# A change to a kernel

A Trainium2 kernel in raw Bass. Each change is traced through the code before it is run; then its result is given, and at the end why.

## The inputs

The reference program's inputs, by name, type and shape:

~~~text
L0_attn_x: float32 [8, 256, 256]
L0_attn_Wq: float32 [256, 2048]
L0_attn_Wk: float32 [256, 512]
L0_attn_Wv: float32 [256, 512]
L0_attn_Wo: float32 [2048, 256]
L0_attn_gq: float32 [128]
L0_attn_gk: float32 [128]
L0_ffn_gate_w: float32 [8, 256]
L0_ffn_w1: float32 [8, 176, 256]
L0_ffn_w2: float32 [8, 256, 176]
L0_ffn_w3: float32 [8, 176, 256]
L0_ffn_sw1: float32 [176, 256]
L0_ffn_sw2: float32 [256, 176]
L0_ffn_sw3: float32 [176, 256]
L0_ffn_expert_bias: float32 [8]
L0_c: float32 [8, 256]
L0_wmod: float32 [256, 1536]
L1_attn_w_q: float32 [128, 256]
L1_attn_w_k: float32 [128, 256]
L1_attn_w_v: float32 [128, 256]
L1_attn_w_o: float32 [256, 128]
L1_attn_gate: float32 [1]
L1_attn_M: float32 [128, 128]
L1_attn_z: float32 [128]
L1_ffn_norm_w: float32 [256]
L1_ffn_gate_w: float32 [16, 256]
L1_ffn_gate_b: float32 [16]
L1_ffn_w1: float32 [16, 512, 256]
L1_ffn_b1: float32 [16, 512]
L1_ffn_w2: float32 [16, 256, 256]
L1_ffn_b2: float32 [16, 256]
L1_c: float32 [8, 256]
L1_wmod: float32 [256, 1536]
~~~

## The kernel

This version passes the check below. Parts that the changes do not touch are left out, as marked.

~~~python
import numpy as np
import concourse.bass as bass
from concourse import mybir
from contextlib import ExitStack
ALU = mybir.AluOpType
ACT = mybir.ActivationFunctionType
AXX = mybir.AxisListType.X
F32 = mybir.dt.float32
BF16 = mybir.dt.bfloat16
U32 = mybir.dt.uint32
I32 = mybir.dt.int32
NB, NT, NU = 8, 16, 128
EXPERTS, TOPK = (8, 16), (2, 4)
NBLK, REG, ROW = 79, 2048 + 128, 529
FIRST, PART = 22, 5
RINGS = 5, 11
PIECES, INSIDE = (range(0, 6), range(6, 11)), (range(0, 5), range(4, 8))
POOLED = (0, 6, 7)
DURING, BEHIND = {5: 0, 6: 0}, {5: -1.1, 6: 0, 7: 0}
SIGNAL = {
    stage: name
    for name, stages in {
        "kv_on_pe": "k_mm v_mm k_t", "kv_on_dve": "k_var k_n k_out", "kv_on_act": "k_sq v_out",
        "rsqrt_on_pool": "ln_rs k_rs q_rs f_rs", "norm_on_dve": "ln_var ln_x",
        "mod_on_pe": "mod_mm modc_mm", "mod_on_dve": "silu mod_out mod_clamp mod_one modc_out",
        "route_on_pe": "f_t f_gate f_rank s_mm s_t", "route_on_act": "f_sq f_src f_ht f_hb f_gb f_sig f_exp s_tanh s_at",
        "route_on_dve": "f_var f_top f_hot f_gw f_sum f_macc f_w f_pos s_act s_x",
        "dense_on_pe": "d_mm d_t d_y", "dense_on_act": "d_tanh d_at", "dense_on_dve": "d_act",
        "gain_on_pool": "f_gain f_x",
        "set_on_act": "silu_t gate_t", "set_on_dve": "b1_one gate zrow ones_v", "set_on_pool": "zeros zrow_0",
        "count_on_pe": "n_mm n_pre n_sel", "count_on_dve": "n_blk n_tab n_bi",
        "block_on_pe": "x_t h_mm y_mm", "block_on_act": "w_in x_out e_tanh", "block_on_dve": "e_a e_b e_g e_act y_out",
        "b2_on_pe": "g_t g_mm", "b2_on_dve": "g_add",
        "lin_on_pe": "qk_mm vv_mm ls_mm num o1_t wo1", "lin_on_dve": "el_min el_out ls_mask den o1", "lin_on_act": "el_exp vv_out o1_out",
        "res_on_dve": "res",
    }.items()
    for stage in stages.split()
}
ENGINE = {
    stage: (engine, float(weight))
    for engine, stages in {
        "PE": "n_mm .25 n_pre .2 n_sel .95 x_t .25 h_mm 1.8 y_mm .95 g_t .25 g_mm .95 h_t .45 k_mm 1.72 v_mm 1.72 k_t .45 mod_mm 1.72 modc_mm 3.6 f_t .45 f_gate .9 f_rank .4 s_mm 1.2 s_t .22 d_mm .3 d_t .42 d_y 2.15 "
              "p_t .33 scores .67 q_mm 1.73 q_t .45 pv .65 wo .87 qk_mm 1.73 vv_mm .87 ls_mm .65 num .56 o1_t .22 wo1 .87",
        "ACT": "w_in 1.45 x_out .38 e_tanh .43 g_out .4 h_mod 1.05 k_sq 1.6 v_out .6 f_ht .62 f_hb .62 f_sig .2 f_sq .9 f_src .9 f_gb .6 f_exp .7 s_tanh .3 s_at .38 d_tanh .35 d_at .7 "
               "silu_t .3 gate_t .2 s_exp .99 p_tout .5 q_tout .62 p_norm .82 o_out .4 el_exp .64 vv_out .4 o1_out .4",
        "DVE": "n_blk .9 n_tab 1.0 n_bi .5 e_a .65 e_b .62 e_g .43 e_act .43 y_out .5 g_add .75 silu .4 b1_one .1 gate .2 zrow .13 ones_v .06 mod_out .7 mod_clamp 1.5 mod_one .3 modc_out .3 ln_var 1.25 ln_x .76 f_var .2 f_top 1.05 f_hot .75 f_gw .5 f_sum .3 f_macc .2 f_w .9 f_pos .95 "
               "s_act .72 s_x .88 d_act .76 k_var .18 k_n .7 k_out .75 q_out .7 q_var .9 s_max .78 s_rec .18 res 1.7 el_min .7 el_out .7 ls_mask .56 den .65 o1 .7",
        "POOL": "y_add 1.87 tok .8 zeros .3 w0_in 1.6 zrow_0 .5 ln_rs .75 k_rs 1.05 q_rs 1.05 f_rs .75 q_sq 1.08 f_mul 1.3 f_add 1.3 f_gain 1.2 f_x 1.2 f_send 1.3",
        "SP": "clear 2.0 w12 1.0 xb 1.2 w2x 1.2 store .1 bc .1 mod_store .1 acc_zero 2.8 zrow_store 2.0",
    }.items()
# ... lines 51 to 57 stand in the diff
    def wait_ge(self, sem, value):
        if self.passed.get(sem.name, 0) < value:
            self.passed[sem.name] = value
            self.eng.wait_ge(sem, value)
class Chain:
    def __init__(self, sem):
        self.sem, self.n = sem, 0
    def up(self):
        self.n += 1
        return 1
class Plan:
    def __init__(self):
        self.order, self.count, self.value, self.turn, self.holder, self.at = [], {}, {}, {}, {}, {}
        self.end, self.clock, self.chains = {}, {}, []
        self.free, self.held = list(POOLED), {}
        self.end.update({("in", load): t for load, t in LANDED.items()})
    def add(self, stage, *key, slot=0, by=1, bank=None, first=False, last=False):
        k = (stage, *key)
        sem = SIGNAL.get(stage, stage), slot
        n = self.count[sem] = self.count.get(sem, 0) + by
        self.value[k] = sem, n
        if bank is not None:
            self.at[k] = bank
        if first:
            self.turn[k] = self.holder.get(bank)
        if last:
            self.holder[bank] = k
        self.order.append(k)
    def chain(self, late, steps, of=None):
        self.chains.append([late, steps, next(steps), 0.0, of])
    def allowance(self, c):
        late, of = c[2].get("late", c[0]), c[4]
        return late + (BEHIND if ("wo", NU - 1) in self.end else DURING).get(of, 0.0)
    def begin(self, c):
        late, steps, ask, ready, _ = c
        t = ready
        for k in ask.get("after", ()):
            if k not in self.end:
                return None, None
            t = max(t, self.end[k] + HOP)
        bank = ask.get("bank")
        if ask.get("first"):
            if bank is None:
                if len(self.free) <= ask.get("leave", 1):
# ... lines 102 to 113 left out
        while self.chains and (until is None or until not in self.end):
# ... lines 115 to 144 left out
def do(stage, *key, **how):
    return {"do": (stage, *key), **how}
def lay_out():
# ... lines 148 to 152 left out
    def to_h(l, b, *after):
        yield from norm(2 * l, b, *after)
        yield do("ln_x", 2 * l, b, after=[("h_t", l, b - 1)] * (b > 0) + [("res", 1, b - 1)] * (l == 1 and b > 0))
        bk = yield do("h_t", l, b, first=True, after=([("modc_out", 0)] + [("q_mm", 8 * b - 9)] * (b >= 2) if l == 0 else [("modc_out", 1)] + [("vv_mm", b - 1)] * (b > 0)))
        yield do("h_mod", l, b, bank=bk, last=True)
    def keys(b, t):
        bk = yield do("k_mm", b, t, first=True, after=[("h_mod", 0, b), ("in", "wk")])
# ... lines 160 to 163 left out
        bk = yield do("k_t", b, t, first=True, after=[("scores", 16 * (b - 1) - 1)] * (b >= 2))
        yield do("k_out", b, t, bank=bk, last=True)
    def values(b, t):
        bk = yield do("v_mm", b, t, first=True, after=[("h_mod", 0, b), ("in", "wv")] + [("pv", 16 * (b - 1) - 1)] * (b >= 2))
# ... lines 168 to 174 left out
    def start():
        yield do("silu_t", 0, after=[("in", "cT")])
        yield do("silu", 0)
        bk = yield do("modc_mm", 0, first=True, after=[("in", "wmA")])
        yield do("modc_out", 0, bank=bk, last=True)
        yield do("silu_t", 1)
        yield do("silu", 1)
    def start_h():
        yield from to_h(0, 0, ("in", "x0"))
        for t in range(2):
            p.chain(KV, keys(0, t))
            p.chain(KV, values(0, t))
    def fill():
        yield do("zeros")
        yield do("w0_in", by=0, after=[("in", "wo")])
        yield do("ones_v")
        yield do("acc_zero", by=16)
        yield do("gate_t", after=[("in", "small1")])
        yield do("gate")
        yield do("b1_one")
    def no_rows():
        yield do("zrow_0", after=[("modc_mm", 1)])
        yield do("zrow", after=[("in", "tables")])
        yield do("zrow_store", by=16)
        for j in range(REG // 128):
            yield do("clear", j, slot=j, by=16)
    def mod_rows(l):
        for n in (1, 2):
            bk = yield do("mod_mm", l, n, first=True, after=[("silu", l), ("in", "wm1" if l else "wmB")])
            yield do("mod_out", l, n, bank=bk, last=True, after=[("mod_store", 0)] * l)
        for i in range(2):
            yield do("mod_clamp", l, i)
        yield do("mod_one", l)
        yield do("mod_store", l, slot=l, by=16)
        if l == 1:
            bk = yield do("modc_mm", 1, first=True)
            yield do("modc_out", 1, bank=bk, last=True)
            for b in range(2):
                yield do("bc", 1, b, slot=4 + b, by=16, aside=True)
            p.chain(LATE, no_rows())
        else:
            for b in range(3):
                yield do("bc", 0, b, slot=b, by=16, aside=True)
            yield from mod_rows(1)
# ... lines 219 to 225 stand in the diff
            yield do("q_tout", n, bank=bk, last=True, after=[("scores", 2 * n - 3)] * (n >= 2))
            yield do("q_var", n, after=[("q_sq", n)])
            yield do("q_rs", n, after=[("s_max", 2 * n - 3)] * (n >= 2))
    def unit(u):
        b, h = u // 16, u % 16
        yield do("scores", u, bank=1 + u % 2, first=True, after=[("q_tout", u // 2), ("k_out", b, 0), ("k_out", b, 1)] + [("scores", u - 1)] * (u > 0))
        if u + 1 < NU:
            p.chain(UNIT, unit(u + 1))
        yield do("s_max", u, bank=1 + u % 2, last=True, after=[("q_rs", u // 2)] + [("p_t", u - 4)] * (u >= 4))
        yield do("s_exp", u)
        yield do("s_rec", u)
        yield do("p_norm", u)
        yield do("p_t", u, bank=3 + u % 2, first=True, after=[("p_t", u - 1)] * (u > 0))
        yield do("p_tout", u, bank=3 + u % 2, after=[("pv", u - 2)] * (u >= 2))
        yield do("pv", u, bank=3 + u % 2, after=[("v_out", b, 0), ("v_out", b, 1)])
        yield do("o_out", u, bank=3 + u % 2, last=True, after=[("wo", u - 2)] * (u >= 2))
        yield do("wo", u, bank=5, first=(h == 0), after=[("in", "wo")] + [("wo", u - 1)] * (u > 0))
        if h == 0 and b + 1 < NB:
            p.chain(KV, att_kv(b + 1))
        if h == 15:
            yield do("res", 0, b, bank=5, last=True, after=[("bc", 0, b)])
            p.chain(FIRSTS, ffn0(b), b)
    def ffn0(b):
        prev = b > 0
        yield from norm(1, b)
        yield do("ln_x", 1, b, after=[("f_mul", 0, b - 1)] * prev)
        yield do("f_mul", 0, b, slot=int(b == NB - 1), after=[("f_t", 0, b - 1)] * prev)
        yield do("f_add", 0, b, slot=int(b == NB - 1))
        bk = yield do("f_t", 0, b, first=True, after=[("s_mm", b - 1, 1), ("d_mm", b - 1, 1, 6), ("d_mm", b - 1, 1, 7)] * prev)
        yield do("f_ht", 0, b, bank=bk)
        yield do("f_hb", 0, b, bank=bk, last=True, aside=True)
        for i in range(2):
            p.chain(SHARED, shared(b, i), b)
        yield do("f_top", 0, b, after=[("f_sig", b, 0), ("f_sig", b, 1)])
        yield do("f_hot", 0, b)
        yield do("f_gw", b, after=[("d_act", b - 1, 1, 7)] * prev)
        for i in range(2):
            for r in range(2):
# ... lines 264 to 266 left out
    def shared(b, i):
        bk = yield do("s_mm", b, i, first=True, after=[("f_ht", 0, b), ("in", "sw")] + [("s_x", b - 1, i)] * (b > 0))
# ... lines 269 to 271 left out
        bk = yield do("s_t", b, i, first=True)
        yield do("s_at", b, i, bank=bk, last=True)
        bk = yield do("d_y", b, i, first=True, after=[("d_at", b, i, 0), ("d_at", b, i, 1)])
# ... lines 275 to 280 left out
        before = [("d_act", b, 0, 6 + r)] if i else [("d_act", b - 1, 1, 6 + r)] * (b > 0)
# ... lines 282 to 288 left out
        bk = yield do("d_t", b, i, h, first=True, after=[("d_act", b, i, e) for e in INSIDE[h]] + was)
# ... lines 290 to 323 left out
        bk = yield do("f_t", 1, b, first=True)
        yield do("f_ht", 1, b, bank=bk, last=True)
        bk = yield do("f_gate", 1, b, first=True)
# ... lines 327 to 330 left out
        bk = yield do("f_rank", 1, b, first=True, after=[("f_macc", 1, b - 1)] * prev, aside=True)
# ... lines 332 to 341 left out
        bk = yield do("g_t", b, first=True)
        yield do("g_out", b, bank=bk, last=True, after=[("g_mm", b - 1)] * (b > 0))
        bk = yield do("g_mm", b, first=True)
# ... lines 345 to 351 left out
        bk = yield do("n_mm", part, first=True, after=[("f_t", 1, NB - 1), ("f_gate", 1, NB - 1)] * part)
# ... lines 353 to 357 left out
    def last_weights():
        yield do("w12", 0, by=48, aside=True, after=[("pv", NU - 17), ("k_mm", NB - 1, 1), ("v_mm", NB - 1, 0), ("v_mm", NB - 1, 1)])
        yield do("w12", 1, by=32, aside=True, after=[("q_mm", NU // 2 - 1)])
        yield do("w12", 2, by=64, aside=True, after=[("wo", NU - 1)])
    def block(n):
        after = [("n_bi", 0), ("store", PART - 1), ("f_send", 1, PART - 1, 1, 3)] + [("q_t", NU // 2 - 1)] * (n == RINGS[0] - 1) + [("y_out", n - RINGS[0]), ("tok", n - RINGS[0])] * (n >= RINGS[0])
# ... lines 364 to 385 left out
    def weights_out():
        for n in range(FIRST):
            yield do("w2x", n, slot=n % 4, by=16, aside=True, after=[("n_bi", 0), ("wo", NU - 1)] + [("y_mm", n - 4)] * (n >= 4))
# ... lines 389 to 412 left out
        load_block(n)
        if n < lo + 4:
            p.add("w2x", n - 2, slot=(n - 2) % 4, by=16)
    for n in range(lo - 1, hi + 3):
        if n + 1 < hi:
            bk = (0, 1)[(n + 1) % 2]
            if n > lo:
                p.add("x_t", n + 1, bank=bk, first=True)
                p.add("w_in", n + 1)
                p.add("x_out", n + 1, bank=bk, last=True)
        if lo <= n < hi:
            bk = 2 + n % 3
            if n > lo:
                p.add("h_mm", n, bank=bk, first=True)
            p.add("e_a", n, bank=bk)
            p.add("e_tanh", n)
            p.add("e_b", n, bank=bk, last=True)
        if lo <= n - 3 < hi:
            p.add("y_out", n - 3, bank=5 + n % 3, last=True)
            p.add("y_add", n - 3, slot=(n - 3) % 2, by=16)
        if lo <= n - 1 < hi:
            p.add("tok", n - 1)
        if lo <= n < hi:
            p.add("e_g", n)
            p.add("e_act", n)
        if lo < n - 2 < hi:
            p.add("y_mm", n - 2, bank=5 + (n + 1) % 3, first=True)
        if n == lo + 1:
            p.add("y_mm", lo, bank=5 + lo % 3, first=True)
        if lo <= n and n + 2 < hi:
            p.add("w2x", n + 2, slot=(n + 2) % 4, by=16)
        if lo <= n and n + ahead < hi:
            load_block(n + ahead)
    p.add("merge", by=16)
    return p
def build(nc, I, out):
    with ExitStack() as ctx:
        def sb(name, shape, dt=F32):
# ... lines 451 to 457 stand in the diff
        macc_set = ctx.enter_context(nc.semaphore("macc_set"))
        own = {e: ctx.enter_context(nc.semaphore(f"{e}_own")) for e in ("dve", "act")}
        def done(stage, *key):
            slot, n = plan.value[(stage, *key)]
            return sems[slot], n
        def mine(stage, *key):
            return sems[plan.value[(stage, *key)][0]]
        bank = [ctx.enter_context(nc.psum_tensor(f"bank{i}", [128, 512], F32)) for i in range(8)]
        modD = [nc.dram_tensor(f"modD{l}", (8, 1536), F32, kind="Internal").ap() for l in range(2)]
        xsD = nc.dram_tensor("xsD", (128 + 16 * REG, ROW), F32, kind="Internal").ap()
        accD = nc.dram_tensor("accD", (2048, 256), F32, kind="Internal").ap()
        RA = sb("RA", [128, 16384])
        RB = sb("RB", [128, 12608])
        X = sb("X", [128, NT, 256])
        BC = sb("BC", [128, 6, 1024])
        SC = sb("SC", [128, 10392])
        RC = RB[:, 5504:12608]
        w13 = RC[:, 0:2816].bitcast(BF16).rearrange("p (c e n) -> p c e n", c=2, e=8)
        w2 = RC[:, 2816:4224].bitcast(BF16).rearrange("p (c n) -> p c n", c=11)
        sw13 = RC[:, 4224:4944].rearrange("p (c n) -> p c n", c=2)
        sw2 = RC[0:88, 5568:6080].rearrange("p (c n) -> p c n", c=2)
        wqkv = RC[:, 6080:6848].rearrange("p (c n) -> p c n", c=2)
        wo1 = RC[:, 6848:7104]
        def ra(a, n):
            return RA[:, a:a + n]
        def sc(a, n):
            return SC[:, a:a + n]
        def pair(a):
            return a.rearrange("p (t n) -> p t n", t=2)
        Wq = ra(0, 4096).rearrange("p (c n) -> p c n", c=2)
        Wk = ra(4096, 1024).rearrange("p (c n) -> p c n", c=2)
        Wv = ra(5120, 1024).rearrange("p (c n) -> p c n", c=2)
        Wo = ra(6144, 4096).rearrange("p (h n) -> p h n", h=16)
        kT = ra(10240, 2048).rearrange("p (r g n) -> p r g n", r=2, g=4)
        Vt = ra(12288, 2048).rearrange("p (r t n) -> p r t n", r=2, t=2)
        hT = ra(14336, 1024).rearrange("p (r c n) -> p r c n", r=2, c=2)
        qT = ra(15360, 1024).rearrange("p (r h n) -> p r h n", r=2, h=2)
        W1 = RA[:, :].rearrange("p (e c n) -> p e c n", e=16, c=2)
# ... lines 496 to 504 left out
        blank = RB[:, 0:256].bitcast(BF16)
# ... lines 506 to 534 left out
        ident = sb("ident", [128, 128])
        cb16 = sb("cb16", [128, 128 * 6], BF16)
        identb, ustrict, ones_b = (cb16[:, 128 * i:128 * i + 128] for i in range(3))
        causal = cb16[:, 384:768]
# ... lines 539 to 547 left out
        gqk = sb("gqk", [128, 3])
# ... lines 549 to 558 left out
        cT = sb("cT", [128, 2, 2, 8])
# ... lines 560 to 589 left out
            v["src"] = v["hh"] if l == 0 else xsc.rearrange("p (t n) -> p t n", t=2)
            return v
        def row(l, b, a):
            return BC[:, (b % 3, 4 + b % 2)[l], a:a + 256].unsqueeze(1).broadcast_to([128, 2, 256])
        def rows(n):
            part = n >= FIRST
            return XB[part][(n - FIRST * part) % RINGS[part]]
        def table(i, n):
            part = n >= FIRST
            return bi[0:1, part, i, n - FIRST * part:n - FIRST * part + 1]
        def psum(stage, *key):
            return bank[plan.at[(stage, *key)]]
        def all_sent():
            return [done("f_send", 1, b, 1, 3) for b in range(4, NB)]
        def sent_first():
            return [done("f_send", 1, b, 1, 3) for b in range(PART - 4, PART)]
        def modulate(eng, on, l, b):
            v = route(l)
            on.wait_ge(*done("ln_x", 2 * l + 1, b))
            on.wait_ge(*done("bc", l, b))
            if b:
                on.wait_ge(*(done("f_t", 0, b - 1) if l == 0 else done("f_x", b - 1)))
            eng.tensor_tensor(v["hh"], v["xn"], row(l, b, 512), ALU.mult).then_inc(mine("f_mul", l, b), 1)
        def shift(eng, on, l, b):
            v = route(l)
            on.wait_ge(*done("f_mul", l, b))
            eng.tensor_tensor(v["hh"], v["hh"], row(l, b, 256), ALU.add).then_inc(mine("f_add", l, b), 1)
        x_v = I["L0_attn_x"].rearrange("b (t p) d -> p (b t) d", p=128)
        x_part = ((0, 2), (2, 4), (4, 8), (8, 12), (12, 16))
        x_of = {b: L[f"x{i}"] for i, (lo, hi) in enumerate(x_part) for b in range(lo // 2, hi // 2)}
        wm = [I[f"L{l}_wmod"].rearrange("(c p) n -> p c n", c=2) for l in range(2)]
        out_v = out.rearrange("b (t p) d -> p b t d", p=128)
        out_r = out.rearrange("b s d -> (b s) d")
        block = ctx.enter_context(nc.Block())
        @block.sync
        def _(sp):
            on = Once(sp)
            sp.dma_start(cT[:, :, :, :].rearrange("p l c n -> p (l c n)"), I["cT"]).then_inc(L["cT"], 16)
# ... lines 628 to 637 stand in the diff
            sp.dma_start(wmod[0][:, :, 512:1536], wm[0][:, :, 512:1536]).then_inc(L["wmB"], 16)
            sp.dma_start(wmod[1], wm[1]).then_inc(L["wm1"], 16)
            sp.dma_start(wqkv, I["wqkv"].rearrange("(c p) n -> p c n", c=2)).then_inc(L["small1"], 16)
            sp.dma_start(wo1, I["wo1"]).then_inc(L["small1"], 16)
            sp.dma_start(sw13[:, :, :], I["sw13"].rearrange("(c p) n -> p c n", c=2)).then_inc(L["sw"], 16)
            sp.dma_start(sw2[:, :, :], I["sw2"].rearrange("(c p) n -> p c n", c=2)).then_inc(L["sw"], 16)
            sp.dma_start(gw1[:, :, :].rearrange("p c n -> p (c n)"), I["gw1"]).then_inc(L["small1"], 16)
            sp.dma_start(gb1[:, :], I["L1_ffn_gate_b"].rearrange("(a n) -> a n", a=1).broadcast_to([128, 16])).then_inc(L["small1"], 16)
            sp.dma_start(nw[:, :], I["nw"]).then_inc(L["small1"], 16)
            sp.dma_start(b1[:, :, :].rearrange("p j e -> p (j e)"), I["b1"]).then_inc(L["bias"], 16)
            sp.dma_start(b2[:, :], I["L1_ffn_b2"]).then_inc(L["bias"], 16)
            sp.dma_start(Mz[:, 0:128], I["L1_attn_M"]).then_inc(L["small1"], 16)
            sp.dma_start(Mz[:, 128:129], I["L1_attn_z"].rearrange("(p a) -> p a", a=1)).then_inc(L["small1"], 16)
            sp.dma_start(gat[:, 0:1], I["L1_attn_gate"].rearrange("(a n) -> a n", a=1).broadcast_to([128, 1])).then_inc(L["small1"], 16)
            def mod_store(l):
                on.wait_ge(*done("mod_one", l))
                sp.dma_start(modD[l][:, 512:1536], mrow[:, 512:1536]).then_inc(mine("mod_store", l), 16)
            def bc(l, b):
                on.wait_ge(*done("mod_store", l))
                if l == 0 and b < 3:
                    on.wait_ge(*done("mod_mm", 0, 2))
                elif l == 0 and b >= 3:
                    on.wait_ge(*done("s_x", b - 3, 1))
                    on.wait_ge(*done("f_add", 0, b - 3))
                elif l == 1 and b >= 2:
                    on.wait_ge(*done("f_gain", b - 2))
                    on.wait_ge(*done("f_gb", b - 2))
                    on.wait_ge(*done("f_add", 1, b - 2))
                else:
                    on.wait_ge(*done("modc_mm", 1))
                sp.dma_start(BC[:, (b % 3, 4 + b % 2)[l], :], modD[l][b:b + 1, 512:1536].broadcast_to([128, 1024])).then_inc(mine("bc", l, b), 16)
            def acc_zero():
                on.wait_ge(*done("zeros"))
                sp.dma_start(accD.rearrange("(a p) n -> p a n", p=128), zz.unsqueeze(1).broadcast_to([128, 16, 256])).then_inc(mine("acc_zero"), 16)
            def zrow_store():
                on.wait_ge(*done("zrow"))
                sp.dma_start(xsD[0:128, :], zt).then_inc(mine("zrow_store"), 16)
            def clear(j):
                on.wait_ge(*done("zrow"))
                to_rows = xsD[128:128 + 16 * REG, :].rearrange("(e a p) n -> a p e n", e=16, p=128)
                sp.dma_start(to_rows[j], zt.unsqueeze(1).broadcast_to([128, 16, ROW])).then_inc(mine("clear", j), 16)
            def xb(n):
# ... lines 680 to 702 left out
                        on.wait_ge(*done("tok", FIRST - 1))
                    if n >= FIRST + RINGS[1]:
                        on.wait_ge(*done("y_out", n - RINGS[1]))
                        on.wait_ge(*done("tok", n - RINGS[1]))
                r = sp.value_load(table(1, n), min_val=0, max_val=16 * REG)
                sp.dma_start(rows(n)[:, 0:ROW], xsD[bass.ds(r, 128), :]).then_inc(mine("xb", n), 16)
            def w2x(n):
                on.wait_ge(*done("n_bi", n >= FIRST))
                on.wait_ge(*done("wo", NU - 1))
                if n >= 4:
                    on.wait_ge(*done("y_mm", n - 4))
                r = sp.value_load(table(0, n), min_val=0, max_val=15)
                sp.dma_start(W2[:, n % 4, :, :].rearrange("p c n -> p (c n)"), I["w2b"][bass.ds(r, 1), :, :].rearrange("a p n -> p (a n)")).then_inc(mine("w2x", n), 16)
            def w12(i):
                if i == 0:
                    on.wait_ge(*done("pv", NU - 17))
                    for t in range(2):
                        on.wait_ge(*done("k_mm", NB - 1, t))
                        on.wait_ge(*done("v_mm", NB - 1, t))
                    parts = ((4, 6), (10, 11), (12, 13))
                elif i == 1:
                    on.wait_ge(*done("q_mm", NU // 2 - 1))
                    parts = ((0, 4), (14, 15))
                else:
                    on.wait_ge(*done("wo", NU - 1))
                    parts = ((6, 10), (11, 12), (13, 14), (15, 16))
                for lo, hi in parts:
                    sp.dma_start(W1[:, lo:hi, :, :].rearrange("p e c n -> p (e c n)"), I["w1"][:, 1024 * lo:1024 * hi]).then_inc(mine("w12", i), 16)
            def store(b):
                on.wait_ge(*done("f_x", b))
                sp.dma_start(out_v[:, b, :, :], X[:, 2 * b:2 * b + 2, :]).then_inc(mine("store", b), 16)
            run = {"mod_store": mod_store, "bc": bc, "acc_zero": acc_zero, "zrow_store": zrow_store,
                   "clear": clear, "xb": xb, "w12": w12, "w2x": w2x, "store": store}
            for stage, *key in plan.order:
                if stage in run:
                    run[stage](*key)
            on.wait_ge(*done("store", NB - 1))
            on.wait_ge(*done("merge"))
# ... lines 741 to 751 stand in the diff
                    on.wait_ge(*done(*held))
            def h_t(l, b):
                ps, x = psum("h_t", l, b), (xnA, xnL)[l]
                on.wait_ge(*done("ln_x", 2 * l, b))
                on.wait_ge(L["ident"], 16)
                clear("h_t", l, b)
                for t in range(2):
                    for c in range(2):
                        m = pe.transpose(ps[:, c * 256 + t * 128:c * 256 + t * 128 + 128], x[:, t, c * 128:c * 128 + 128], ident[:, :])
# ... lines 761 to 771 stand in the diff
            def v_mm(b, t):
                ps = psum("v_mm", b, t)
                on.wait_ge(*done("h_mod", 0, b))
                on.wait_ge(L["wv"], 16)
                clear("v_mm", b, t)
                for c in range(2):
                    m = pe.matmul(ps[:, :], hT[:, b % 2, c, t * 128:t * 128 + 128], Wv[:, c, :], start=(c == 0), stop=(c == 1))
                m.then_inc(mine("v_mm", b, t), 1)
            def k_t(b, t):
                ps = psum("k_t", b, t)
                on.wait_ge(*done("k_n", b, t))
                clear("k_t", b, t)
                for g in range(4):
                    m = pe.transpose(ps[:, g * 128:g * 128 + 128], kn[:, t, g * 128:g * 128 + 128], ident[:, :])
                m.then_inc(mine("k_t", b, t), 1)
            def mod_mm(l, n):
                on.wait_ge(*done("silu", l))
                on.wait_ge(L["wm1" if l else "wmB"], 16)
                clear("mod_mm", l, n)
                for c in range(2):
                    m = pe.matmul(psum("mod_mm", l, n)[0:8, :], sT[:, l, c, :], wmod[l][:, c, 512 * n:512 * n + 512], start=(c == 0), stop=(c == 1))
                m.then_inc(mine("mod_mm", l, n), 1)
            def modc_mm(l):
                on.wait_ge(*done("silu", l))
                on.wait_ge(L["wm1" if l else "wmA"], 16)
                clear("modc_mm", l)
                for j in range(4):
                    for c in range(2):
                        m = pe.matmul(psum("modc_mm", l)[:, 8 * j:8 * j + 8], wmod[l][:, c, 128 * j:128 * j + 128], sT[:, l, c, :], start=(c == 0), stop=(c == 1))
                m.then_inc(mine("modc_mm", l), 1)
            def f_t(l, b):
                v = route(l)
                on.wait_ge(*done("f_add" if l == 0 else "f_src", *((l, b) if l == 0 else (b,))))
                clear("f_t", l, b)
                for i in range(2):
                    for c in range(2):
                        m = pe.transpose(psum("f_t", l, b)[:, i * 256 + c * 128:i * 256 + c * 128 + 128], v["src"][:, i, c * 128:c * 128 + 128], ident[:, :])
                m.then_inc(mine("f_t", l, b), 1)
            def f_gate(l, b):
                v = route(1)
                on.wait_ge(*done("f_ht", 1, b))
                on.wait_ge(L["small1"], 128)
# ... lines 814 to 818 left out
            def f_rank(l, b):
# ... lines 820 to 824 left out
                on.wait_ge(L["cb16"], 32)
# ... lines 826 to 832 left out
            def s_mm(b, i):
                v = route(0)
                on.wait_ge(*done("f_ht", 0, b))
                on.wait_ge(L["sw"], 32)
# ... lines 837 to 840 left out
            def s_t(b, i):
                on.wait_ge(*done("s_act", b, i))
                clear("s_t", b, i)
                for c in range(2):
                    m = pe.transpose(psum("s_t", b, i)[0:88, c * 128:c * 128 + 128], sact[:, i, c * 88:c * 88 + 88], ident[:, :])
                m.then_inc(mine("s_t", b, i), 1)
            def d_mm(b, i, e):
                ps = psum("d_mm", b, i, e)
                on.wait_ge(*done("f_hb", 0, b))
                on.wait_ge(L["w0"], 32)
                clear("d_mm", b, i, e)
                for c in range(2):
                    m = pe.matmul(ps[:, 0:352], hhB[:, i, c, :], w13[:, c, e, :], start=(c == 0), stop=(c == 1))
                m.then_inc(mine("d_mm", b, i, e), 1)
            def d_t(b, i, h):
                ps = psum("d_t", b, i, h)[:, :].bitcast(BF16)
                for e in INSIDE[h][-2:]:
                    on.wait_ge(*done("d_act", b, i, e))
                on.wait_ge(L["cb16"], 32)
                clear("d_t", b, i, h)
                for k, c in enumerate(PIECES[h]):
                    m = pe.transpose(ps[:, 128 * k:128 * k + 128], dact[:, 128 * c:128 * c + 128], identb)
                m.then_inc(mine("d_t", b, i, h), 1)
            def d_y(b, i):
                ps = psum("d_y", b, i)
                on.wait_ge(*done("s_at", b, i))
                on.wait_ge(*done("d_at", b, i, 0))
                on.wait_ge(*done("d_at", b, i, 1))
                clear("d_y", b, i)
                for c in range(2):
                    pe.matmul(ps[:, 0:256], actT[:, i, c, :], sw2[:, c, :], start=(c == 0), stop=False)
                for c in range(11):
                    m = pe.matmul(ps[:, 0:256], dactT[:, c, :], w2[:, c, :], start=False, stop=(c == 10))
                m.then_inc(mine("d_y", b, i), 1)
            def p_t(u):
                on.wait_ge(*done("p_norm", u))
                clear("p_t", u)
                for n in range(3):
                    m = pe.transpose(psum("p_t", u)[:, n * 128:n * 128 + 128], P[:, u % 4, n * 128:n * 128 + 128], ident[:, :])
                m.then_inc(mine("p_t", u), 1)
            def scores(u):
                b, h = u // 16, u % 16
                ps, q, k = bank[1 + u % 2], qT[:, (u // 2) % 2, u % 2, :], kT[:, b % 2, h // 4, :]
                on.wait_ge(*done("q_tout", u // 2))
                on.wait_ge(*done("k_out", b, 0))
                on.wait_ge(*done("k_out", b, 1))
                clear("scores", u)
                pe.matmul(ps[:, 0:128], q[:, 0:128], k[:, 0:128], start=True, stop=True)
                pe.matmul(ps[:, 128:384], q[:, 128:256], k[:, 0:256], start=True, stop=True).then_inc(mine("scores", u), 1)
            def q_mm(p):
# ... lines 891 to 896 stand in the diff
                        m = pe.matmul(psum("q_mm", p)[:, t * 256:t * 256 + 256], hT[:, b % 2, c, t * 128:t * 128 + 128], Wq[:, c, h * 128:h * 128 + 256], start=(c == 0), stop=(c == 1))
                m.then_inc(mine("q_mm", p), 1)
            def q_t(p):
                on.wait_ge(*done("q_out", p))
                on.wait_ge(L["ident"], 16)
                clear("q_t", p)
                for i in range(2):
                    for t in range(2):
                        m = pe.transpose(psum("q_t", p)[:, i * 256 + t * 128:i * 256 + t * 128 + 128], qrow[:, t * 256 + i * 128:t * 256 + i * 128 + 128], ident[:, :])
                m.then_inc(mine("q_t", p), 1)
            def pv(u):
                b, h = u // 16, u % 16
                v = Vt[:, b % 2, :, (h // 4) * 128:(h // 4) * 128 + 128]
                on.wait_ge(*done("p_tout", u))
                on.wait_ge(*done("v_out", b, 0))
                on.wait_ge(*done("v_out", b, 1))
                pe.matmul(psum("pv", u)[:, 0:256], v[:, 0, :], PT[:, u % 2, 0:256], start=True, stop=False, skip_group_check=True)
                pe.matmul(psum("pv", u)[:, 128:256], v[:, 1, :], PT[:, u % 2, 256:384], start=False, stop=True, skip_group_check=True).then_inc(mine("pv", u), 1)
            def wo(u):
                h = u % 16
                on.wait_ge(*done("o_out", u))
                on.wait_ge(L["wo"], 16)
                if h == 0:
                    clear("wo", u)
                for t in range(2):
                    m = pe.matmul(bank[5][:, t * 256:t * 256 + 256], OT[:, u % 2, t * 128:t * 128 + 128], Wo[:, h, :], start=(h == 0 and t == 0), stop=(h == 15), skip_group_check=True)
                m.then_inc(mine("wo", u), 1)
            def n_mm(part):
                ps, Mt = psum("n_mm", part), Macc[:, (PART, NB)[part], :]
                on.wait_ge(*done("f_macc", 1, (PART, NB)[part] - 1))
                clear("n_mm", part)
                pe.matmul(ps[0:16, 0:1], Mt, ones_b[:, 0:1], start=True, stop=True)
                pe.matmul(ps[0:1, 16:32], ones_b[:, 0:1], Mt, start=True, stop=True).then_inc(mine("n_mm", part), 1)
            def n_pre(part):
                on.wait_ge(*done("n_blk", part))
                pe.matmul(psum("n_pre", part)[0:16, 40:41], ustrict[0:16, 0:16], spb[0:16, 0:1], start=True, stop=True).then_inc(mine("n_pre", part), 1)
            def n_sel(part):
                ps, w, E = psum("n_sel", part), nw_[part], 16
# ... lines 935 to 938 left out
            def x_t(n):
                on.wait_ge(*done("xb", n))
                clear("x_t", n)
                for c in range(2):
                    m = pe.transpose(psum("x_t", n)[:, c * 128:c * 128 + 128], rows(n)[:, c * 128:c * 128 + 128], ident[:, :])
# ... lines 944 to 961 left out
            def g_t(b):
# ... lines 963 to 965 left out
                for t in range(2):
                    m = pe.transpose(ps[0:16, 128 * t:128 * t + 128], src[:, t, 257:273], ident[:, :])
                m.then_inc(mine("g_t", b), 1)
            def g_mm(b):
                on.wait_ge(*done("g_out", b))
                on.wait_ge(L["bias"], 32)
# ... lines 972 to 975 left out
            def qk_mm(b):
                ps = psum("qk_mm", b)
                on.wait_ge(*done("h_mod", 1, b))
                on.wait_ge(L["small1"], 128)
# ... lines 980 to 1009 left out
            def o1_t(b):
                on.wait_ge(*done("o1", b, 1))
                clear("o1_t", b)
                for t in range(2):
                    m = pe.transpose(psum("o1_t", b)[:, t * 128:t * 128 + 128], o1b[:, t, :], ident[:, :])
# ... lines 1015 to 1021 left out
            run = {"h_t": h_t, "k_mm": k_mm, "v_mm": v_mm, "k_t": k_t, "mod_mm": mod_mm, "modc_mm": modc_mm, "f_t": f_t, "f_gate": f_gate, "f_rank": f_rank,
                   "s_mm": s_mm, "s_t": s_t, "d_mm": d_mm, "d_t": d_t, "d_y": d_y, "p_t": p_t, "scores": scores, "q_mm": q_mm, "q_t": q_t, "pv": pv, "wo": wo, "n_mm": n_mm,
# ... lines 1024 to 1029 left out
        def _(act):
            on = Once(act)
            act.dma_start(X[:, 0:2, :], x_v[:, 0:2, :]).then_inc(L["x0"], 16)
            act.dma_start(ident[:, :], I["ident"]).then_inc(L["ident"], 16)
            def silu_t(l):
                on.wait_ge(L["cT"], 16)
                act.activation(th[:, l, :, :], cT[:, l, :, :], ACT.Tanh, scale=0.5).then_inc(mine("silu_t", l), 1)
                if l == 0:
                    tables()
            def tables():
                for k, n in enumerate(("L0_attn_gq", "L0_attn_gk")):
                    act.dma_start(gqk[:, k:k + 1], I[n].rearrange("(p a) -> p a", a=1)).then_inc(L["gqk"], 16)
                for dst, name in ((iotaE[:, :], "iotaE"), (baseE[:, :], "base"), (ecol[:, :], "ecol"),
                                  (iotaB[:, :], "iotaB"), (tokid[:, :], "tokid"), (rowB[0:1, :], "rowB")):
                    act.dma_start(dst, I[name]).then_inc(L["tables"], 16)
                act.dma_start(ebias[:, :], I["L0_ffn_expert_bias"].rearrange("(a n) -> a n", a=1).broadcast_to([128, 8])).then_inc(L["tables"], 16)
            def h_mod(l, b):
                ps, dst = psum("h_mod", l, b), hT[:, b % 2, :, :] if l == 0 else h1
                on.wait_ge(*done("h_t", l, b))
                on.wait_ge(*done("modc_out", l))
                if l == 0 and b >= 2:
                    on.wait_ge(*done("q_mm", 8 * b - 9))
                if l == 1 and b:
                    on.wait_ge(*done("vv_mm", b - 1))
                for c in range(2):
                    m = act.activation(dst[:, c, :], ps[:, c * 256:c * 256 + 256], ACT.Identity, bias=modT[:, l, c, b:b + 1], scale=modT[:, l, 2 + c, b:b + 1])
                m.then_inc(mine("h_mod", l, b), 1)
            def k_sq(b, t):
                ps = psum("k_sq", b, t)
                on.wait_ge(*done("k_mm", b, t))
# ... lines 1060 to 1072 left out
            def s_exp(u):
                s = sm[:, u % 4, :]
                on.wait_ge(*done("s_max", u))
                act.activation(P[:, u % 4, 0:128], P[:, u % 4, 0:128], ACT.Exp, bias=s[:, 2:3], scale=-1.0, accum_out=s[:, 4:5])
                act.activation(P[:, u % 4, 128:384], P[:, u % 4, 128:384], ACT.Exp, bias=s[:, 3:4], scale=-1.0, accum_out=s[:, 5:6]).then_inc(mine("s_exp", u), 1)
# ... lines 1078 to 1082 left out
            def q_tout(p):
                on.wait_ge(*done("q_t", p))
                if p >= 2:
                    on.wait_ge(*done("scores", 2 * p - 3))
# ... lines 1087 to 1093 left out
            def o_out(u):
                on.wait_ge(*done("pv", u))
                if u >= 2:
                    on.wait_ge(*done("wo", u - 2))
                act.activation(OT[:, u % 2, :], psum("o_out", u)[:, 0:256], ACT.Copy).then_inc(mine("o_out", u), 1)
            def gate_t():
                on.wait_ge(L["small1"], 128)
# ... lines 1101 to 1122 left out
            def f_ht(l, b):
# ... lines 1124 to 1130 left out
                else:
                    on.wait_ge(L["small1"], 128)
# ... lines 1133 to 1159 left out
            def f_exp(b):
                v = route(1)
                on.wait_ge(*done("f_top", 1, b))
                for i in range(2):
                    m = act.activation(v["gk"][:, i, :], v["v8"][:, i, 0:4], ACT.Exp, bias=v["w"][:, 88 + i:89 + i], accum_out=v["w"][:, 90 + i:91 + i])
# ... lines 1165 to 1173 left out
            def w_in(n):
                on.wait_ge(*done("n_bi", n >= FIRST))
                on.wait_ge(*done("w12", 2))
                on.wait_ge(L["small1"], 128)
# ... lines 1178 to 1213 left out
            run = {"silu_t": silu_t, "h_mod": h_mod, "k_sq": k_sq, "v_out": v_out, "s_exp": s_exp, "p_tout": p_tout, "p_norm": p_norm, "q_tout": q_tout, "o_out": o_out, "gate_t": gate_t, "f_sq": f_sq,
# ... lines 1215 to 1220 left out
        def _(dve):
            on, ch, ex = Once(dve), Chain(own["dve"]), {}
            dve.memset(blank, 0.0).then_inc(blank_set, 1)
# ... lines 1224 to 1226 left out
            def silu(l):
# ... lines 1228 to 1230 left out
                dve.tensor_tensor(sT[:, l, :, :], th[:, l, :, :], cT[:, l, :, :], ALU.mult).then_inc(mine("silu", l), 1)
# ... lines 1232 to 1303 left out
            def f_top(l, b):
                v, E = route(l), EXPERTS[l]
                if l == 0:
                    for i in range(2):
                        on.wait_ge(*done("f_sig", b, i))
                    on.wait_ge(L["tables"], 112)
# ... lines 1310 to 1326 left out
            def f_hot(l, b):
# ... lines 1328 to 1331 left out
                on.wait_ge(L["tables"], 112)
# ... lines 1333 to 1415 left out
            def k_n(b, t):
# ... lines 1417 to 1420 left out
                if b == 0 and t == 0:
                    on.wait_ge(L["gqk"], 32)
                    dve.scalar_tensor_tensor(gqk[:, 2:3], gqk[:, 0:1], -1.0, gqk[:, 1:2], ALU.mult, ALU.mult).then_inc(ch.sem, ch.up())
                dve.tensor_tensor(kn[:, t, :].rearrange("p (g n) -> p g n", g=4), ps[:, :].rearrange("p (g n) -> p g n", g=4),
                                  kr[:, t, 0:4].unsqueeze(2).broadcast_to([128, 4, 128]), ALU.mult).then_inc(mine("k_n", b, t), 1)
            def k_out(b, t):
# ... lines 1427 to 1429 left out
                if b >= 2:
                    on.wait_ge(*done("scores", 16 * (b - 1) - 1))
                dve.tensor_scalar(kT[:, b % 2, :, t * 128:t * 128 + 128], ps[:, :].rearrange("p (g n) -> p g n", g=4), gqk[:, 2:3], None, ALU.mult).then_inc(mine("k_out", b, t), 1)
            def b1_one():
                on.wait_ge(L["bias"], 32)
# ... lines 1435 to 1444 left out
            def zrow():
                on.wait_ge(*done("zrow_0"))
                on.wait_ge(L["tables"], 112)
                dve.tensor_copy(zt[:, 256:257].bitcast(U32), tokid[:, 16:17]).then_inc(mine("zrow"), 1)
            def q_out(p):
                on.wait_ge(*done("q_mm", p))
# ... lines 1451 to 1461 left out
            def s_max(u):
                ps, s = bank[1 + u % 2], sm[:, u % 4, :]
                rq = qs[:, (u // 2) % 2, 4 + 2 * (u % 2):6 + 2 * (u % 2)]
                on.wait_ge(*done("scores", u))
                on.wait_ge(*done("q_rs", u // 2))
                on.wait_ge(L["cb16"], 32)
# ... lines 1468 to 1475 left out
            def res(l, b):
                ps, tmp, g = psum("res", l, b), (resA, xnL)[l], BC[:, (b % 3, 4 + b % 2)[l], 0:256]
                on.wait_ge(*(done("wo", 16 * b + 15) if l == 0 else done("wo1", b)))
# ... lines 1479 to 1582 left out
            def ls_mask(b):
                on.wait_ge(*done("ls_mm", b))
                on.wait_ge(L["cb16"], 32)
# ... lines 1586 to 1616 left out
        def _(pool):
            on = Once(pool)
            pool.dma_start(cb16[:, :], I["cb16"]).then_inc(L["cb16"], 16)
            pool.dma_start(mask1[:, :], I["mask1"]).then_inc(L["cb16"], 16)
# ... lines 1621 to 1665 left out
            def w0_in():
                on.wait_ge(L["wo"], 16)
                pool.dma_start(w13[:, :, :, :].rearrange("p c e n -> p c (e n)"), I["w13"].rearrange("(c p) n -> p c n", c=2)).then_inc(L["w0"], 16)
                pool.dma_start(w2, I["w2"].rearrange("(c p) n -> p c n", p=128)).then_inc(L["w0"], 16)
# ... lines 1670 to 1696 left out
def consts():
    k = np.arange(128)
    c = {"ident": np.eye(128, dtype=np.float32)}
    tri = (k[None, :] > k[:, None]) * np.float32(1e30)
    c["cb16"] = np.concatenate([np.eye(128), k[None, :] > k[:, None], np.ones((128, 128)), tri, 0 * tri, tri], 1).astype(np.float32)
# ... lines 1702 to 1711 left out
def kernel(**inputs):
# ... lines 1713 to 1715 left out
    f = {k: a[k] for k in ("L0_attn_x", "L0_attn_Wq", "L0_attn_Wk", "L0_attn_Wv", "L0_attn_Wo", "L0_attn_gq", "L0_attn_gk",
                           "L0_ffn_expert_bias", "L0_wmod", "L1_wmod", "L1_attn_gate", "L1_attn_M", "L1_attn_z",
                           "L1_ffn_gate_b", "L1_ffn_b2")}
    f["cT"] = np.stack([a["L0_c"], a["L1_c"]]).reshape(2, 8, 2, 128).transpose(3, 0, 2, 1).reshape(128, 32)
# ... lines 1720 to 1742 left out
~~~

## The check

Each version is built for the chip and then run in the instruction-level simulator with its race detector on. The run must end, and the outputs must be finite and agree with the reference within bounds. A version can fail by a data race, a semaphore race, a deadlock, NaN or inf, wrong values, a read of memory that it has not written, or a refusal by the build. The simulator fills memory that was never written with NaN and refuses most reads of bytes that still belong to an earlier tile.

## Change 1, to the kernel above

~~~diff
--- before.py
+++ after.py
@@ -51,7 +51,7 @@
     for stage, weight in zip(stages.split()[::2], stages.split()[1::2])
 }
 HOP, LANDING = 0.2, {"bc": 5.0, "mod_store": 4.0, "clear": 14.0, "w12": 11.0, "xb": 3.2, "w2x": 3.5, "y_add": 4.0, "f_send": 3.0, "store": 4.0}
-LANDED = {"x0": 4.5, "cT": 4.0, "wmA": 6.0, "wk": 10.0, "wv": 11.5, "wq": 17.0, "wo": 24.0, "x": 30.0, "wmB": 45.0, "wm1": 50.0, "sw": 55.0, "small1": 55.0, "tables": 20.0, "w0": 60.0}
+LANDED = {"x0": 4.5, "cT": 4.0, "wmA": 6.0, "wk": 10.0, "wv": 11.5, "wq": 12.5, "wq2": 16.5, "wo": 24.0, "x": 30.0, "wmB": 45.0, "wm1": 50.0, "sw": 55.0, "small1": 55.0, "tables": 20.0, "w0": 60.0}
 class Once:
     def __init__(self, eng):
         self.eng, self.passed = eng, {}
@@ -219,7 +219,7 @@
     def queries():
         for n in range(NU // 2):
             b = n // 8
-            bk = yield do("q_mm", n, first=True, leave=0, after=[("h_mod", 0, b), ("in", "wq")] + [("scores", 2 * n - 3)] * (n >= 2))
+            bk = yield do("q_mm", n, first=True, leave=0, after=[("h_mod", 0, b), ("in", "wq2" if n >= 2 else "wq")] + [("scores", 2 * n - 3)] * (n >= 2))
             yield do("q_out", n, bank=bk, last=True, after=[("q_sq", n - 1), ("q_t", n - 1)] * (n > 0))
             yield do("q_sq", n, aside=True, after=[("q_var", n - 1)] * (n > 0))
             bk = yield do("q_t", n, first=True, leave=0)
@@ -451,7 +451,7 @@
             return ctx.enter_context(nc.sbuf_tensor(name, shape, dt))
         plan = lay_out()
         sems = {k: ctx.enter_context(nc.semaphore(f"{k[0]}_{k[1]}")) for k in plan.count}
-        LOADS = ("x0", "x1", "x2", "x3", "x4", "cT", "wmA", "wmB", "wm1", "ident", "wk", "wv", "wq", "wo", "gqk", "tables", "cb16", "sw", "small1", "bias", "w0")
+        LOADS = ("x0", "x1", "x2", "x3", "x4", "cT", "wmA", "wmB", "wm1", "ident", "wk", "wv", "wq", "wq2", "wo", "gqk", "tables", "cb16", "sw", "small1", "bias", "w0")
         L = {k: ctx.enter_context(nc.semaphore(f"in_{k}")) for k in LOADS}
         consts_set = ctx.enter_context(nc.semaphore("consts_set"))
         blank_set = ctx.enter_context(nc.semaphore("blank_set"))
@@ -628,10 +628,12 @@
             sp.dma_start(wmod[0][:, :, 0:512], wm[0][:, :, 0:512]).then_inc(L["wmA"], 16)
             sp.dma_start(Wk, I["L0_attn_Wk"].rearrange("(c p) n -> p c n", c=2)).then_inc(L["wk"], 16)
             sp.dma_start(Wv, I["L0_attn_Wv"].rearrange("(c p) n -> p c n", c=2)).then_inc(L["wv"], 16)
-            sp.dma_start(Wq, I["L0_attn_Wq"].rearrange("(c p) n -> p c n", c=2)).then_inc(L["wq"], 16)
+            wq_v = I["L0_attn_Wq"].rearrange("(c p) n -> p c n", c=2)
+            sp.dma_start(Wq[:, :, 0:512], wq_v[:, :, 0:512]).then_inc(L["wq"], 16)
+            sp.dma_start(Wq[:, :, 512:2048], wq_v[:, :, 512:2048]).then_inc(L["wq2"], 16)
             sp.dma_start(X[:, 2:4, :], x_v[:, 2:4, :]).then_inc(L["x1"], 16)
             sp.dma_start(Wo, I["L0_attn_Wo"].rearrange("(h p) n -> p h n", p=128)).then_inc(L["wo"], 16)
-            on.wait_ge(L["wq"], 16)
+            on.wait_ge(L["wq2"], 16)
             for i in (2, 3, 4):
                 lo, hi = x_part[i]
                 sp.dma_start(X[:, lo:hi, :], x_v[:, lo:hi, :]).then_inc(L[f"x{i}"], 16)
@@ -741,11 +743,11 @@
         @block.tensor
         def _(pe):
             on = Once(pe)
-            def blanks(n):
+            def blanks(n, ps):
                 on.wait_ge(blank_set, 1)
                 for _ in range(n):
-                    pe.matmul(bank[7][:, :], blank[:, 0:128], blank, start=True, stop=True)
-            blanks(10)
+                    pe.matmul(ps[:, :], blank[:, 0:128], blank, start=True, stop=True)
+            blanks(13, bank[7])
             def clear(*stage):
                 held = plan.turn[stage]
                 if held is not None:
@@ -761,11 +763,11 @@
                 m.then_inc(mine("h_t", l, b), 1)
             def k_mm(b, t):
                 ps = psum("k_mm", b, t)
+                clear("k_mm", b, t)
                 if (b, t) == (0, 0):
-                    blanks(6)
+                    blanks(6, ps)
                 on.wait_ge(*done("h_mod", 0, b))
                 on.wait_ge(L["wk"], 16)
-                clear("k_mm", b, t)
                 for c in range(2):
                     m = pe.matmul(ps[:, :], hT[:, b % 2, c, t * 128:t * 128 + 128], Wk[:, c, :], start=(c == 0), stop=(c == 1))
                 m.then_inc(mine("k_mm", b, t), 1)
@@ -891,6 +893,8 @@
                 b, h = p // 8, 2 * (p % 8)
                 on.wait_ge(*done("h_mod", 0, b))
                 on.wait_ge(L["wq"], 16)
+                if p >= 2:
+                    on.wait_ge(L["wq2"], 16)
                 clear("q_mm", p)
                 for t in range(2):
                     for c in range(2):
~~~

### Trace

**1. The hunks, in order.**
- `LANDED`: `"wq"` goes from 17.0 to 12.5 and `"wq2": 16.5` is new. These are planner times, loaded into `self.end` as `("in", load)`.
- `queries`: `q_mm` n names `("in", "wq2")` from n = 2 and `("in", "wq")` below that.
- `LOADS`: one more name, so one more semaphore, `in_wq2`.
- SP: the Wq load is split into columns 0:512 (semaphore wq) and 512:2048 (semaphore wq2). The wait before x2 to x4 moves to wq2.
- PE `blanks`: it takes a target, and the opening count goes from 10 to 13, still into bank 7.
- `k_mm`: `clear` moves ahead of the blanks, and the six blanks of (0, 0) write `ps` instead of bank 7.
- `q_mm`: an extra wait on wq2 when p >= 2.

**2. Do the two DMAs write all of Wq, once?**
`Wq = ra(0, 4096)` viewed as `(c n)` with c = 2 is [128, 2, 2048]. The first DMA writes n 0 to 511 for both c, and the second writes 512 to 2047. Together they cover 2048 columns per c with no overlap. The source `wq_v` is the same rearrangement sliced with the same ranges, so the shapes are [128, 2, 512] and [128, 2, 1536] on both sides. Partitions come from dim 0, and the rows inside are contiguous runs of 2048 and 6144 bytes. With 128 partitions and two runs each, the descriptor count is far below the 65,535 limit. Both DMAs are legal.

**3. Which columns does each q_mm read, and behind which semaphore?**
The code is `b, h = p // 8, 2 * (p % 8)`, and the operand is `Wq[:, c, h * 128:h * 128 + 256]`.
- p = 0: h = 0, columns 0:256, in the first piece.
- p = 1: h = 2, columns 256:512, still the first piece, ending exactly at its edge.
- p = 2: h = 4, columns 512:768, the first of the second piece. `if p >= 2: on.wait_ge(L["wq2"], 16)` stands before it.
- p = 7: h = 14, columns 1792:2048, covered.
- p = 8: h = 0, columns 0:256 again. wq was awaited at p = 0, and `Once` remembers it for this engine.
- p = 63: columns 1792:2048, covered.

Each semaphore belongs to one DMA that adds 16. A DMA's full 16 means all its data landed, as the Trainium skill's DMA page states, and no other increment can fill the count. The boundary 2 in the planner, in the wait and in the column split agree. No read goes ahead of its write.

**4. Does anything else rely on the old wq semaphore?**
SP's wait now names wq2. It need not prove that wq landed. What follows it, as printed, are loads into X columns from `x_part[2:]` and then into wmod and other buffers, all disjoint from Wq, so nothing there needs wq.

The region is next overwritten by `w12(1)`, parts (0, 4). W1 has 16 * 2 * n columns over 16384, so one e takes 1024 words, and e 0 to 3 are RA 0:4096, which is Wq exactly. That function waits on `done("q_mm", NU // 2 - 1)`. PE reached q_mm 63 only after both wq and wq2, so both loads and all readers precede the overwrite. Lines 630 to 637 are in the diff, and other left-out lines could use `L["wq"]`; those are unseen.

**5. Can the SP wait on wq2 lock anything?**
It waits for a DMA issued three lines earlier on the same queue, and that DMA has no condition of its own. It ends.

**6. The opening blanks: 13 matmuls into bank 7.**
`blank` is RB[:, 0:256] seen as bf16, which is 512 elements, so the moving operand is [128, 512], the stationary is [128, 128] and the output is 512 fp32 columns, one bank. The memset increments `blank_set` and `blanks` waits for 1. The stop and start flags are both True. A pooled stage that takes bank 7 first has `turn` None and so no clear. Its first access is a PE write, and PE matmuls start and complete in program order. A reader on another engine waits for that later matmul's semaphore, so the extra three change nothing in ordering.

**7. The six blanks at k_mm(0, 0): does the new bank race?**
They now write the bank that the plan gave k_mm(0, 0). The order is `clear("k_mm", b, t)`, then `blanks(6, ps)`, then the waits on h_mod and wk, then the real matmuls. `clear` waits for `plan.turn`, the stage that last released this bank, so any ScalarE or VectorE read of the earlier holder has finished before the first blank writes. If the turn is None, nobody but PE used the bank.

The planner marks the bank held from `first` onward, so no other stage is given it between the clear and `last`. The next readers, such as k_sq, wait on k_mm's own increment, attached to the last real matmul, which completes after the blanks. No bank collision is possible here. The old target, bank 7, could have been held by someone else at that point, and this move removes that exposure.

**8. Do the blanks leave anything in the sums?**
The first real matmul has `start=(c == 0)`, writing `ps[:, :]`, all 512 columns, so the written-bits of the whole bank are cleared and the zeros are overwritten. The c = 1 matmul then adds. The values are those of before.

**9. Can the earlier clear deadlock?**
Between its old and new place stand only PE waits and matmuls without increments. The awaited stage precedes k_mm in the plan, and PE would have waited for it at this stage in any case. The set of waits before k_mm's increment is identical. `clear` is defined before k_mm runs. The name also exists on SP as a function of j, but in a separate scope.

**10. The blank's bytes.**
The six later reads of RB 0:256 still come before k_mm(0, 0)'s increment, at the same spot in the PE stream. Who overwrites those columns, and behind what, is in left-out lines. A writer gated on k_mm or something later stays safe.

**11. The re-laid plan.**
With wq at 12.5, q_mm 0 and 1 can be placed earlier, so bank choices and per-engine order may shift. The question is whether a function relied on the order instead of a wait. q_mm waits on h_mod, its weights and its bank's previous holder. q_t waits on q_out; q_tout waits on q_t and on scores 2p-3. s_max waits on scores and q_rs; h_mod of b >= 2 waits on q_mm 8b-9. The bodies of q_out and q_sq are left out. `("in", "wq2")` exists in `self.end`, so the planner does not stall on it. Queries stay one sequential chain, so q_mm n+1 cannot hold a bank against q_t n.

**12. Semaphore count.**
One more is added. The total over all slots cannot be formed from the printed lines.

**13. Weighing.**
Nothing printed fails. The riskiest new access is q_mm 2 reading columns 512:768 from the second load, closed by `if p >= 2: on.wait_ge(L["wq2"], 16)`. Next is the blanks' write into `ps`, closed by the `clear` now ahead of it. What remains is a race hidden in unseen bodies and exposed by the shifted plan, which is possible but not indicated. The forecast is a pass.

Verdict before the run: it passes the check (chance of passing: 88 in 100).

### Result

The version passed the check. It also gave the right result on a Trainium2 chip.

## Why change 1 passed

A near version failed with a data race:

~~~text
PsumBankConflict: PSUM bank conflict (core 0): DVE READ(bank7) and the earlier PE WRITE(bank7) both use PSUM bank 7, partitions 0-31, and nothing orders them: the earlier instruction is PE instruction #35 and engine DVE is only synchronized with PE instructions through #29.
Prior Instruction I-2663 :  PE Matmult out=[dt.float32@bank7_set:[[512, 128], [1, 512]]] in=[dt.bfloat16@RB_set:[[25216, 128], [1, 512]], dt.bfloat16@RB_set:[[25216, 128], [1, 128]]] start_tensor_calc=True stop_tensor_calc=True tile_size=(128, 128) tile_position=(0, 0) 
[cut]
~~~

From that version to this one:

~~~diff
--- before.py
+++ after.py
@@ -744,9 +744,9 @@
         def _(pe):
             on = Once(pe)
-            def blanks(n):
+            def blanks(n, ps):
                 on.wait_ge(blank_set, 1)
                 for _ in range(n):
-                    pe.matmul(bank[7][:, :], blank[:, 0:128], blank, start=True, stop=True)
-            blanks(13)
+                    pe.matmul(ps[:, :], blank[:, 0:128], blank, start=True, stop=True)
+            blanks(13, bank[7])
             def clear(*stage):
                 held = plan.turn[stage]
@@ -764,9 +764,9 @@
             def k_mm(b, t):
                 ps = psum("k_mm", b, t)
+                clear("k_mm", b, t)
                 if (b, t) == (0, 0):
-                    blanks(6)
+                    blanks(6, ps)
                 on.wait_ge(*done("h_mod", 0, b))
                 on.wait_ge(L["wk"], 16)
-                clear("k_mm", b, t)
                 for c in range(2):
                     m = pe.matmul(ps[:, :], hT[:, b % 2, c, t * 128:t * 128 + 128], Wk[:, c, :], start=(c == 0), stop=(c == 1))
~~~

The place most easily broken is the six warm-up matmuls at `k_mm(0, 0)`. They write a whole PSUM bank, carry no increment, and run before the stage's own result.

The passing version writes them into `ps`, the bank that the plan gave `k_mm`, and only after `clear("k_mm", b, t)`. That call waits for the stage that last released the bank. Later readers wait for the increment on the stage's last matmul, and by the Trainium skill's TensorE page matmuls complete in program order. `start=(c == 0)` then overwrites all 512 columns.

The near version sent them to `bank[7]` with no such wait. Its message names a PE write of bank 7 with bf16 operands from RB and both flags True, which is a blank, and a DVE read of bank 7 ordered only through PE #29. PE #35 is six past that, which fits the six blanks. The reader is likely `q_out`; the message does not name it. The deciding rule comes from the message and the PSUM page: two engines may not use one bank and quadrant unordered.

The original kernel also used bank 7 here. No printed line guarded it; likely its plan left bank 7 without a pending reader. The Wq split is closed by `if p >= 2: on.wait_ge(L["wq2"], 16)`.

The trace in hindsight. The forecast was right. Step 7 decided it: the move to `ps` behind `clear` removes the exposure of "bank 7", which the near version's message confirms. Step 3's columns recount correctly: p = 1 ends at 512, p = 2 starts there, p = 63 ends at 2048. Step 4's RA 0:4096 for parts (0, 4) also holds. 

Step 7 relied on left-out lines of `begin` and `run` for how a bank stays held. Steps 10 and 11 left open the writers of RB 0:256 and unseen stage bodies, and step 12 the semaphore total. The pass settles those doubts for the checker, and the separate chip run gave the right result.

To carry over. When filler matmuls write PSUM in the middle of a planned kernel, check that they target a bank their own stage already holds and come after the wait for its last holder, especially when changed load times re-lay the plan.
